# Layer 0 edge aggregation: softmax weights moved from the VectorE one-hot build to a ScalarE row scaling, with a pairwise one-hot built from bfloat16 node numbers

A Trainium2 kernel in raw Bass, reviewed for correctness before it was run.

## The reference

~~~python
import numpy as np
import jax
import jax.numpy as jnp
def _softmax(x, axis=-1):
    return jax.nn.softmax(x, axis=axis)
def _gelu(x):
    return jax.nn.gelu(x, approximate=True)
def _silu(x):
    return jax.nn.silu(x)
def _sigmoid(x):
    return jax.nn.sigmoid(x)
def _layernorm(x, axis=-1, eps=1e-05):
    m = jnp.mean(x, axis=axis, keepdims=True)
    v = jnp.var(x, axis=axis, keepdims=True)
    return (x - m) / jnp.sqrt(v + eps)
def _scatter_add(tgt, idx, src, axis=0):
    return tgt.at[idx].add(src)
def _segment_sum(src, seg, n):
    return jax.ops.segment_sum(src, seg, n)
kernel_name = 'mk_gnn_preln_d4_gnn_r8_8381df'
def setup_inputs(seed: int=0):
    np.random.seed(seed)
    _w = jnp.asarray
    def _rec_inputs():
        import jax
        import jax.numpy as jnp
        _gk = jax.random.key(seed)
        x = -0.000202 + 1 * jax.random.normal(jax.random.fold_in(_gk, 1), (6250, 128), jnp.float32)
        _s = jax.random.randint(jax.random.fold_in(_gk, 2), (100000,), 0, 6250, jnp.int32)
        _d = jax.random.randint(jax.random.fold_in(_gk, 3), (100000,), 0, 6250, jnp.int32)
        _loop = jnp.arange(6250, dtype=jnp.int32)
        src = jnp.concatenate([_s, _d, _loop])
        dst = jnp.concatenate([_d, _s, _loop])
        _o = jnp.argsort(dst, stable=True)
        src = src[_o]
        dst = dst[_o]
        edge_attr_128 = -8.16379e-05 + 0.999858 * jax.random.normal(jax.random.fold_in(_gk, 11), (206250, 128), jnp.float32)
        return (x, src, dst, edge_attr_128)
    x, src, dst, edge_attr_128 = _rec_inputs()
    def _L0_gnn_setup():
        import jax, jax.numpy as jnp
        import numpy as np
        N_NODES = 6250
        N_EDGES = 100000
        DIM = 128
        key = jax.random.key(seed)
        k1, k2, k3, k4, k5, k6 = jax.random.split(key, 6)
        x = jax.random.normal(k1, (N_NODES, DIM), dtype=jnp.float32)
        edge_index = jax.random.randint(k2, (2, N_EDGES), 0, N_NODES, dtype=jnp.int64)
        W_w = jax.random.normal(k3, (DIM, DIM), dtype=jnp.float32) * (1.0 / np.sqrt(DIM))
        W_b = jax.random.normal(k4, (DIM,), dtype=jnp.float32) * 0.01
        a_w = jax.random.normal(k5, (2 * DIM, 1), dtype=jnp.float32) * (1.0 / np.sqrt(2 * DIM))
        a_b = jax.random.normal(k6, (1,), dtype=jnp.float32) * 0.01
        return {'x': x, 'edge_index': edge_index, 'W_w': W_w, 'W_b': W_b, 'a_w': a_w, 'a_b': a_b}
    _L0_gnn_all = _L0_gnn_setup()
    _L0_gnn_in = {k: v for k, v in _L0_gnn_all.items() if k in ('W_w', 'W_b', 'a_w', 'a_b')}
    del _L0_gnn_all
    def _L1_gnn_setup():
        import jax, jax.numpy as jnp
        import numpy as np
        N = 6250
        E = 100000
        D = 128
        H = 128
        LN_EPS = 1e-05
        def _layer_norm(x, gamma, beta):
            mu = jnp.mean(x, axis=-1, keepdims=True)
            var = jnp.mean(jnp.square(x - mu), axis=-1, keepdims=True)
            return (x - mu) * jax.lax.rsqrt(var + LN_EPS) * gamma + beta
        key = jax.random.key(seed)
        ks = jax.random.split(key, 9)
        s_d = 1.0 / np.sqrt(D)
        s_h = 1.0 / np.sqrt(H)
        return {'node_embeddings': jax.random.normal(ks[0], (N, D), dtype=jnp.float32), 'edge_embeddings': jax.random.normal(ks[1], (E, D), dtype=jnp.float32), 'edge_index_list': jax.random.randint(ks[2], (2, E), 0, N, dtype=jnp.int64), 'ln_gamma': jnp.ones((D,), dtype=jnp.float32), 'ln_beta': jnp.zeros((D,), dtype=jnp.float32), 'phi_w1': jax.random.normal(ks[3], (D, H), dtype=jnp.float32) * s_d, 'phi_b1': jnp.zeros((H,), dtype=jnp.float32), 'phi_w2': jax.random.normal(ks[4], (H, D), dtype=jnp.float32) * s_h, 'phi_b2': jnp.zeros((D,), dtype=jnp.float32), 'theta_w': jax.random.normal(ks[5], (D, D), dtype=jnp.float32) * s_d, 'theta_b': jnp.zeros((D,), dtype=jnp.float32)}
    _L1_gnn_all = _L1_gnn_setup()
    _L1_gnn_in = {k: v for k, v in _L1_gnn_all.items() if k in ('ln_gamma', 'ln_beta', 'phi_w1', 'phi_b1', 'phi_w2', 'phi_b2', 'theta_w', 'theta_b')}
    del _L1_gnn_all
    def _L2_gnn_setup():
        import jax, jax.numpy as jnp
        import numpy as np
        N = 12500
        E = 100000
        D = 128
        OUT = 128
        key = jax.random.key(seed)
        k = jax.random.split(key, 6)
        x = jax.random.normal(k[0], (N, D), dtype=jnp.float32)
        edge_index = jax.random.randint(k[1], (2, E), 0, N, dtype=jnp.int64)
        Wl = jax.random.normal(k[2], (D, OUT), dtype=jnp.float32) / np.sqrt(D)
        bl = jax.random.normal(k[3], (OUT,), dtype=jnp.float32) * 0.01
        Wr = jax.random.normal(k[4], (D, OUT), dtype=jnp.float32) / np.sqrt(D)
        br = jax.random.normal(k[5], (OUT,), dtype=jnp.float32) * 0.01
        return {'x': x, 'edge_index': edge_index, 'Wl': Wl, 'bl': bl, 'Wr': Wr, 'br': br}
    _L2_gnn_all = _L2_gnn_setup()
    _L2_gnn_in = {k: v for k, v in _L2_gnn_all.items() if k in ('Wl', 'bl', 'Wr', 'br')}
    del _L2_gnn_all
    def _L3_gnn_setup():
        import jax, jax.numpy as jnp
        import numpy as np
        N = 6250
        E = 100000
        IN = 128
        OUT = 32
        H = 4
        NEG_SLOPE = 0.2
        key = jax.random.key(seed)
        k1, k2, k3, k4, k5 = jax.random.split(key, 5)
        x = jax.random.normal(k1, (N, IN), dtype=jnp.float32)
        edge_index = jax.random.randint(k2, (2, E), 0, N, dtype=jnp.int32)
        W = jax.random.normal(k3, (H * OUT, IN), dtype=jnp.float32) * (1.0 / np.sqrt(IN))
        att_src = jax.random.normal(k4, (1, H, OUT), dtype=jnp.float32) * (1.0 / np.sqrt(OUT))
        att_dst = jax.random.normal(k5, (1, H, OUT), dtype=jnp.float32) * (1.0 / np.sqrt(OUT))
        bias = jnp.zeros((H * OUT,), dtype=jnp.float32)
        return {'x': x, 'edge_index': edge_index, 'W': W, 'att_src': att_src, 'att_dst': att_dst, 'bias': bias}
    _L3_gnn_all = _L3_gnn_setup()
    _L3_gnn_in = {k: v for k, v in _L3_gnn_all.items() if k in ('W', 'att_src', 'att_dst', 'bias')}
    del _L3_gnn_all
    return {'x': x, 'src': src, 'dst': dst, 'edge_attr_128': edge_attr_128, 'L0_gnn_W_w': _L0_gnn_in['W_w'], 'L0_gnn_W_b': _L0_gnn_in['W_b'], 'L0_gnn_a_w': _L0_gnn_in['a_w'], 'L0_gnn_a_b': _L0_gnn_in['a_b'], 'L1_gnn_ln_gamma': _L1_gnn_in['ln_gamma'], 'L1_gnn_ln_beta': _L1_gnn_in['ln_beta'], 'L1_gnn_phi_w1': _L1_gnn_in['phi_w1'], 'L1_gnn_phi_b1': _L1_gnn_in['phi_b1'], 'L1_gnn_phi_w2': _L1_gnn_in['phi_w2'], 'L1_gnn_phi_b2': _L1_gnn_in['phi_b2'], 'L1_gnn_theta_w': _L1_gnn_in['theta_w'], 'L1_gnn_theta_b': _L1_gnn_in['theta_b'], 'L2_gnn_Wl': _L2_gnn_in['Wl'], 'L2_gnn_bl': _L2_gnn_in['bl'], 'L2_gnn_Wr': _L2_gnn_in['Wr'], 'L2_gnn_br': _L2_gnn_in['br'], 'L3_gnn_W': _L3_gnn_in['W'], 'L3_gnn_att_src': _L3_gnn_in['att_src'], 'L3_gnn_att_dst': _L3_gnn_in['att_dst'], 'L3_gnn_bias': _L3_gnn_in['bias']}
def reference(x, src, dst, edge_attr_128, L0_gnn_W_w, L0_gnn_W_b, L0_gnn_a_w, L0_gnn_a_b, L1_gnn_ln_gamma, L1_gnn_ln_beta, L1_gnn_phi_w1, L1_gnn_phi_b1, L1_gnn_phi_w2, L1_gnn_phi_b2, L1_gnn_theta_w, L1_gnn_theta_b, L2_gnn_Wl, L2_gnn_bl, L2_gnn_Wr, L2_gnn_br, L3_gnn_W, L3_gnn_att_src, L3_gnn_att_dst, L3_gnn_bias):
    import jax
    import jax.numpy as jnp
    def _L0_gnn_ref(x, edge_index, W_w, W_b, a_w, a_b):
        import jax, jax.numpy as jnp
        import numpy as np
        N_NODES = 6250
        N_EDGES = 100000
        DIM = 128
        h = x @ W_w + W_b
        row, col = (edge_index[0], edge_index[1])
        a_src, a_dst = (a_w[:DIM], a_w[DIM:])
        e = h[row] @ a_src + h[col] @ a_dst + a_b
        e = jax.nn.leaky_relu(e, negative_slope=0.01)
        attention = jax.nn.softmax(e, axis=0)
        msg = attention * h[col]
        out = jax.ops.segment_sum(msg, row, num_segments=N_NODES)
        return out
    def _L1_gnn_ref(node_embeddings, edge_embeddings, edge_index_list, ln_gamma, ln_beta, phi_w1, phi_b1, phi_w2, phi_b2, theta_w, theta_b):
        import jax, jax.numpy as jnp
        import numpy as np
        N = 6250
        E = 100000
        D = 128
        H = 128
        LN_EPS = 1e-05
        def _layer_norm(x, gamma, beta):
            mu = jnp.mean(x, axis=-1, keepdims=True)
            var = jnp.mean(jnp.square(x - mu), axis=-1, keepdims=True)
            return (x - mu) * jax.lax.rsqrt(var + LN_EPS) * gamma + beta
        silu = jax.nn.silu
        x = _layer_norm(node_embeddings, ln_gamma, ln_beta)
        center = edge_index_list[0]
        neigh = edge_index_list[1]
        x_c = x[center]
        x_n = x[neigh]
        s = edge_embeddings + x_c + x_n
        h = silu(s) @ phi_w1 + phi_b1
        theta_edge = silu(h) @ phi_w2 + phi_b2
        edge_msg = x_n * theta_edge
        agg = jax.ops.segment_sum(edge_msg, center, num_segments=N)
        out = silu(x + agg) @ theta_w + theta_b
        return out
    def _L2_gnn_ref(x, edge_index, Wl, bl, Wr, br):
        import jax, jax.numpy as jnp
        import numpy as np
        N = 12500
        E = 100000
        D = 128
        OUT = 128
        n = x.shape[0]
        tgt = edge_index[0]
        nbr = edge_index[1]
        agg_sum = jax.ops.segment_sum(x[nbr], tgt, num_segments=n)
        deg = jax.ops.segment_sum(jnp.ones((edge_index.shape[1],), x.dtype), tgt, num_segments=n)
        agg = agg_sum / jnp.maximum(deg, 1.0)[:, None]
        out = jax.nn.relu(x @ Wl + bl + agg @ Wr + br)
        norm = jnp.linalg.norm(out, axis=1, keepdims=True) + 1e-06
        return out / norm
    def _L3_gnn_ref(x, edge_index, W, att_src, att_dst, bias):
        import jax, jax.numpy as jnp
        import numpy as np
        N = 6250
        E = 100000
        IN = 128
        OUT = 32
        H = 4
        NEG_SLOPE = 0.2
        loop = jnp.arange(N, dtype=edge_index.dtype)
        src = jnp.concatenate([edge_index[0], loop])
        dst = jnp.concatenate([edge_index[1], loop])
        h = (x @ W.T).reshape(N, H, OUT)
        a_src = (h * att_src).sum(-1)
        a_dst = (h * att_dst).sum(-1)
        alpha = a_src[src] + a_dst[dst]
        alpha = jax.nn.leaky_relu(alpha, NEG_SLOPE)
        amax = jax.ops.segment_max(alpha, dst, num_segments=N)
        ex = jnp.exp(alpha - amax[dst])
        denom = jax.ops.segment_sum(ex, dst, num_segments=N)
        w = ex / denom[dst]
        msg = h[src] * w[:, :, None]
        out = jax.ops.segment_sum(msg, dst, num_segments=N)
        return out.reshape(N, H * OUT) + bias
    edge_index = jnp.stack([src, dst])
    h = jnp.maximum(_layernorm(x, axis=-1), 0.0)
    x = x + _L0_gnn_ref(h, edge_index, L0_gnn_W_w, L0_gnn_W_b, L0_gnn_a_w, L0_gnn_a_b)
    h = jnp.maximum(_layernorm(x, axis=-1), 0.0)
    x = x + _L1_gnn_ref(h, edge_attr_128, edge_index, L1_gnn_ln_gamma, L1_gnn_ln_beta, L1_gnn_phi_w1, L1_gnn_phi_b1, L1_gnn_phi_w2, L1_gnn_phi_b2, L1_gnn_theta_w, L1_gnn_theta_b)
    h = jnp.maximum(_layernorm(x, axis=-1), 0.0)
    x = x + _L2_gnn_ref(h, edge_index, L2_gnn_Wl, L2_gnn_bl, L2_gnn_Wr, L2_gnn_br)
    h = jnp.maximum(_layernorm(x, axis=-1), 0.0)
    x = x + _L3_gnn_ref(h, edge_index, L3_gnn_W, L3_gnn_att_src, L3_gnn_att_dst, L3_gnn_bias)
    return x
_drawn_inputs = setup_inputs
def setup_inputs(seed=0):
    import zlib
    import numpy as np
    out = dict(_drawn_inputs(seed))
    spreads = {'L1_gnn_ln_gamma': (1.0, 0.2),
     'L1_gnn_ln_beta': (0.0, 0.1),
     'L1_gnn_phi_b1': (0.0, 0.1),
     'L1_gnn_phi_b2': (0.0, 0.1),
     'L1_gnn_theta_b': (0.0, 0.351),
     'L3_gnn_bias': (0.0, 0.354)}
    factors = {'L0_gnn_W_w': 8.0,
     'L0_gnn_W_b': 8.0,
     'L0_gnn_a_w': 8.0,
     'L2_gnn_Wl': 3.646,
     'L2_gnn_bl': 8.0,
     'L2_gnn_Wr': 5.027,
     'L2_gnn_br': 8.0,
     'L3_gnn_att_src': 4.364,
     'L3_gnn_att_dst': 8.0}
    for name, (base, spread) in spreads.items():
        noise = np.random.default_rng([zlib.crc32(name.encode()), seed]).standard_normal(out[name].shape)
        drawn = base * np.exp(spread * noise) if base else spread * noise
        out[name] = jnp.asarray(drawn.astype(out[name].dtype))
    for name, factor in factors.items():
        out[name] = (out[name] * factor).astype(out[name].dtype)
    return out
~~~

## The kernel before

This version passed the check below.

Parts that the change does not touch are left out, as marked.

~~~python
import concourse.bass as bass
from concourse import mybir
from contextlib import ExitStack
F32 = mybir.dt.float32
I32 = mybir.dt.int32
BF16 = mybir.dt.bfloat16
ALU = mybir.AluOpType
ACT = mybir.ActivationFunctionType
AX = mybir.AxisListType
ENG = mybir.EngineType
P = 128
N, E, D = 6250, 206250, 128
HEADS, HEAD_DIM = 4, 32
NB = -(-N // P)
NP = NB * P
LAST = N - (NB - 1) * P
DUMMY = NP - 1
HALF = 16
PAIRS = HALF // 2
ET = 1616
E_LAST = E - (P - 1) * ET
NPAIR = -(-((E + NB * (2 * P - 1)) // (2 * P)) // (2 * PAIRS)) * 2 * PAIRS
NT = 2 * NPAIR
NH = NT // HALF
NTX = NT + 4 * HALF
SLOTS = NT * P
W = 132
ROW = D + W
NPX = NTX // 2
QC = NPX // P
UNUSED = NPX - -(-E // (2 * P))
NFILL = NB + UNUSED
NTR = 2 * (NPAIR + UNUSED + NB)
NBLK = NB + 1
EMPTY_DST = NB * P
FAR = -1.0e6
NEG = -1.0e30
BIG = 2.0 ** 100
FENCE = -2.0 ** 126
BY_PAIR = 2 * P + 1
IG = 16
NMEET = 4896
JR = 40
NJ = JR * P
TPP = NTX // P
XW = D + 2
assert NMEET % (3 * IG) == 0 and NMEET >= NTX + (NB - 1) * NB + (IG - 1) * NB and NJ >= NMEET + 2 * IG and NTX % P == 0 and QC * 2 == TPP
LN_EPS = 1e-5
assert (P * ET - E) <= HALF * P and NH % 2 == 0 and NPX % P == 0 and ET * P >= E + 2 * P
BLOCK_RANGE = "block numbers are clamped to 0..NB-1 where they are made"
# ... lines 51 to 54 left out
class PhaseSemaphores:
    def __init__(self, nc):
        self.nc, self.taken = nc, []
    def __call__(self):
        self.taken.append(self.nc.alloc_semaphore(fresh("sem")))
# ... lines 60 to 81 left out
def gnn_kernel(nc, ins, out):
    es = ExitStack()
    sb = lambda shape, dt=F32: es.enter_context(nc.sbuf_tensor(fresh("buf"), shape, dt))
    dram = lambda name, shape, dt=F32: nc.dram_tensor(name, shape, dt).ap()
# ... lines 86 to 104 left out
    with es:
# ... lines 106 to 119 left out
        with nc.sbuf_tensor([1, NPX], I32) as runs, nc.sbuf_tensor([1, 1], I32) as unsorted:
            with nc.sbuf_tensor([P, 3, ET], I32) as ends:
# ... lines 122 to 124 left out
        with nc.sbuf_tensor([P, NB, W], F32) as agg:
# ... lines 126 to 128 left out
        with nc.sbuf_tensor([P, NB, 3, D], BF16) as tab3, nc.sbuf_tensor([P, NPX], F32) as keep:
            l1_nodes(nc, c, ins, qtab[0:1, :], table1, tab3, keep, loc_by_src)
            l1_edges(nc, c, ins, blk_a, table1, rows, tab3, keep, loc_by_src, running)
        with nc.sbuf_tensor([P, NB, W], F32) as agg:
            c["agg"] = agg
            l1_finish(nc, c, ins, table1, running, last_pairs)
            with nc.sbuf_tensor([P, 2, NJ], BF16) as ends_of, nc.sbuf_tensor([1, NJ], I32) as dst_blk, nc.sbuf_tensor([1, NJ // IG], I32) as src_blk:
                l2_lists(nc, c, qtab, tile_rows, starts, meet_rows, ends_of, dst_blk, src_blk)
                with nc.sbuf_tensor([P, NB, 3, XW], BF16) as parts:
# ... lines 138 to 140 left out
        with nc.sbuf_tensor([P, NB, 2 * HEADS], F32) as seg:
            with nc.sbuf_tensor([P, NTX], F32) as final, nc.sbuf_tensor([P, NPX], F32) as fence, nc.sbuf_tensor([P, NPX, HEADS], F32) as adst:
# ... lines 143 to 147 left out
def constants_phase(nc, ins, c):
    x_sb, ident = c["x"], c["ident"]
    with nc.semaphore() as made, nc.semaphore() as loaded, nc.semaphore() as pool_chain, nc.Block() as block:
# ... lines 151 to 179 left out
def rank_phase(nc, c, ins, ends, blk_a, blk_b, last_pairs, last_pairs_b, runs, unsorted, rows, listed, by_loc, no_by_loc, ordered, qtab):
    es = ExitStack()
    sb = lambda shape, dt=F32: es.enter_context(nc.sbuf_tensor(fresh("buf"), shape, dt))
    sem = PhaseSemaphores(nc)
    es.callback(sem.give_back)
    G, BY_ACT = HALF // 2, NBLK // 2
    ones = c["ones"]
    with es:
# ... lines 188 to 202 left out
        ps = es.enter_context(nc.psum_tensor(fresh("psum"), [P, 3, 512], F32))
        psP = es.enter_context(nc.psum_tensor(fresh("psum"), [P, 4, 512], F32))
        marked, placed, place_zero = (sem() for _ in range(3))
        BANK = ET // 4
# ... lines 207 to 211 left out
        with nc.Block() as block:
# ... lines 213 to 432 left out
            def _(dve):
# ... lines 434 to 449 left out
                def count_sources(n):
                    STEP = 5
# ... lines 452 to 550 left out
def spread_phase(nc, ins, c, negm, blk_b, runs, unsorted, rows, listed, ordered, qtab, lists, loc_rows, fences, a_parts):
    es = ExitStack()
    sb = lambda shape, dt=F32: es.enter_context(nc.sbuf_tensor(fresh("buf"), shape, dt))
# ... lines 554 to 556 left out
    WT, G = D + 2, HALF // 2
    SCORE = D + D + 1
    assert NH % R == 0 and R * HALF <= 2 * NB and G * NB <= 512 and PAIRS == 8
    with es:
# ... lines 561 to 572 left out
        psT = es.enter_context(nc.psum_tensor(fresh("psum"), [P, 2, G * P], BF16))
        psX = es.enter_context(nc.psum_tensor(fresh("psum"), [P, 2, 512], F32))
        psS = es.enter_context(nc.psum_tensor(fresh("psum"), [P, 2, 512], F32))
        psM = es.enter_context(nc.psum_tensor(fresh("psum"), [P, 512], F32))
# ... lines 577 to 583 left out
        PLACE, SCORED = 17, 6
        NI = NH // R
# ... lines 586 to 593 left out
        with nc.Block() as block:
# ... lines 595 to 632 left out
            def _(pool):
                nc.gpsimd.iota(slot[:], [[1, 2]], base=0, channel_multiplier=2, allow_small_or_imprecise_dtypes=True)
                nc.gpsimd.iota(numbers[:], [[P, NB]], base=0, channel_multiplier=0, allow_small_or_imprecise_dtypes=True)
                nc.gpsimd.iota(dump[:], [[1, R * HALF]], base=2 * (NPAIR + UNUSED), channel_multiplier=NTR, allow_small_or_imprecise_dtypes=True).then_inc(consts, 1)
                with pool.Fori(0, NH // R) as i:
                    for h in range(R):
# ... lines 639 to 681 left out
            def _(pe):
# ... lines 683 to 685 left out
                pe.sem_inc(scored, 2)
                pe.wait_ge(numbered, 1)
                with pe.Fori(0, NH // R) as i:
                    for h in range(R):
# ... lines 690 to 703 left out
                        def find(g):
# ... lines 705 to 708 left out
                            last.then_inc(scored, 1)
                        pe.wait_ge(hot, n + 1)
                        pe.wait_ge(dst_kept, 2 * n + 1)
                        turn(0, 0, dst_turned)
# ... lines 713 to 746 left out
            def _(dve):
# ... lines 748 to 766 left out
                def find_places(n, h, i):
# ... lines 768 to 783 left out
                    for w in range(2):
                        last = nc.vector.tensor_tensor(sel[:, b, w], bc(iota[:].unsqueeze(1), [P, PAIRS, P, 2]),
                                                       bc(locs[:, b, w, :].rearrange("p (a t) -> p a t", t=2).unsqueeze(2), [P, PAIRS, P, 2]), ALU.is_equal)
                    last.then_inc(hot, 1)
                    lp.link(nc.vector.tensor_copy(node[:], field(1)))
                    lp.link(nc.vector.tensor_tensor(key[:], node[:], field(2).bitcast(F32), ALU.subtract))
# ... lines 790 to 837 left out
def load_order_by_dst(nc, qtab, lists, idx, loc, final, fence):
    with (nc.sbuf_tensor([P, NPX], I32) as pair_blk, nc.semaphore() as loaded, nc.semaphore() as dve_chain, nc.Block() as block):
# ... lines 840 to 853 left out
KB = 7
assert NB % KB == 0
GB = 4
GROUPS = [(first, min(GB, NB - first)) for first in range(0, NB, GB)]
# ... lines 858 to 880 left out
class NodeProduct:
    def __init__(self, es, nc, sb, sem, terms):
        self.terms = terms
        self.hT = sb([P, 2, terms, GB * P])
        self.psT = es.enter_context(nc.psum_tensor(fresh("psum"), [P, 2, terms, 512], F32))
        self.psO = es.enter_context(nc.psum_tensor(fresh("psum"), [P, 2, 512], F32))
        self.transposed, self.turned, self.produced, self.consumed = (sem() for _ in range(4))
def product_tensor(nc, pe, m, ident, ready, blocks, weights):
    for g in range(len(GROUPS) + 1):
        if g < len(GROUPS):
# ... lines 891 to 921 left out
def l0_nodes(nc, c, ins, a_src, a_parts, ends):
    es = ExitStack()
    sb = lambda shape, dt=F32: es.enter_context(nc.sbuf_tensor(fresh("buf"), shape, dt))
    sem = lambda: es.enter_context(nc.semaphore(fresh("sem")))
# ... lines 926 to 986 left out
def half_of(i, h, ahead=0, R=2):
    return i * (R * HALF) + (h + ahead) * HALF
def compared(nc, c, oh, locs, count):
    return nc.vector.tensor_tensor(oh, bc(c["iota"][:].unsqueeze(1), [P, count, P]), bc(locs.unsqueeze(2), [P, count, P]), ALU.is_equal)
def onehot(nc, c, oh, tile0):
    for t in range(HALF):
        last = nc.vector.tensor_scalar(oh[:, t, :], c["iota"][:], c["loc"][:, bass.ds(tile0 + t, 1)], None, ALU.is_equal)
    return last
def gather_half(nc, pool, table, stage, rows, sem, used):
    for t in range(HALF):
        nc.gpsimd.indirect_dma_start(rows[:, t, 0:used], None, table, bass.IndirectOffsetOnAxis(ap=stage[:, t:t + 1], axis=0)).then_inc(sem, 16)
def pair_blocks(nc, engine, blk, i, h, ahead=0, R=2):
    return nc.values_load_multi_w_load_instructions(
        blk[0:1, bass.ds(i * (R * PAIRS) + (h + ahead) * PAIRS, PAIRS)], engines=[engine], min_val=0, max_val=NB - 1,
        skip_runtime_bounds_check_because=BLOCK_RANGE)[1]
def sum_pairs(nc, ps, oh, rows, width):
    for q in range(PAIRS):
        for s in range(2):
            last = nc.tensor.matmul(ps[:, q // 3, (q % 3) * W:(q % 3) * W + width], oh[:, 2 * q + s, :], rows[:, 2 * q + s, 0:width],
                                    start=(s == 0), stop=(s == 1))
    return last
def add_pairs(nc, dve, agg, ps, blocks, width, added, i, h, R=2):
    for q in range(PAIRS):
        dve.wait_ge(added, i * (R * PAIRS) + (h * PAIRS + q + 1))
        a = flat(agg[:, bass.ds(blocks[q], 1), 0:width])
        nc.vector.tensor_tensor(a, a, ps[:, q // 3, (q % 3) * W:(q % 3) * W + width], ALU.add).then_inc(added, 1)
def turn_onehot(nc, c, oh, psT, sg):
    for t in range(4):
        last = nc.tensor.transpose(psT[:, sg % 2, t * P:(t + 1) * P], oh[:, 4 * sg + t, :], c["ident"][:])
    return last
def l0_edges(nc, c, blk, negm, stored):
    es = ExitStack()
    sb = lambda shape, dt=F32: es.enter_context(nc.sbuf_tensor(fresh("buf"), shape, dt))
    sem = PhaseSemaphores(nc)
    es.callback(sem.give_back)
    agg, R = c["agg"], 4
    assert NH % R == 0 and NT + R * HALF <= NTX
    with es:
        rows, oh, p = sb([P, R, HALF, W]), sb([P, 2, HALF, P]), sb([P, 2, HALF])
        psA = es.enter_context(nc.psum_tensor(fresh("psum"), [P, 2, 3, 512], F32))
        cleared, saved, weights, weighed, partly, summed, added = (sem() for _ in range(7))
        got = [sem() for _ in range(R)]
        by_tile = stored.rearrange("(p t) c -> p t c", p=P)
        NI = NH // R
        with nc.Block() as block:
            @block.sync
            def _(sp):
                for s in range(R):
                    sp.dma_start(rows[:, s], by_tile[:, s * HALF:(s + 1) * HALF, D:ROW]).then_inc(got[s], 16)
                with sp.Fori(0, NI) as i:
                    for s in range(R):
                        sp.wait_ge(summed, R * i + (s + 1))
                        sp.wait_ge(saved, R * i + (s + 1))
                        sp.dma_start(rows[:, s], by_tile[:, bass.ds(i * (R * HALF) + (s + R) * HALF, HALF), D:ROW]).then_inc(got[s], 16)
                for s in range(R):
                    sp.wait_ge(got[s], 16 * NI + 16)
            @block.scalar
            def _(act):
                with act.Fori(0, NI) as i:
                    for s in range(R):
                        n = R * i + s
                        act.wait_ge(got[s], 16 * i + 16)
                        act.wait_ge(weighed, n + 1)
                        nc.scalar.activation(p[:, s % 2, :], rows[:, s, :, D + 1:D + 2].rearrange("p t o -> p (t o)"), ACT.Exp, bias=negm).then_inc(weights, 1)
                        tiles = bass.ds(i * (R * HALF) + s * HALF, HALF)
                        nc.scalar.copy(c["loc"][:, tiles].unsqueeze(2), rows[:, s, :, W - 2:W - 1])
                        nc.scalar.copy(c["idx"][:, tiles].unsqueeze(2), rows[:, s, :, W - 1:W].bitcast(I32)).then_inc(saved, 1)
            @block.tensor
            def _(pe):
                with pe.Fori(0, NI) as i:
                    for s in range(R):
                        n = R * i + s
                        pe.wait_ge(weighed, n + 3)
                        pe.wait_ge(added, PAIRS * n + 1)
                        for q in range(PAIRS):
                            for k in range(2):
                                t = 2 * q + k
                                last = nc.tensor.matmul(psA[:, s % 2, q // 3, (q % 3) * W:(q % 3) * W + D + 1], oh[:, s % 2, t, :], rows[:, s, t, 0:D + 1],
                                                        start=(k == 0), stop=(k == 1))
                            if q == 2:
                                last.then_inc(partly, 1)
                        last.then_inc(summed, 1)
            @block.vector
            def _(dve):
                def weigh(n, s, i):
                    dve.wait_ge(weights, n + 1)
                    if not isinstance(n, int) or n >= 2:
                        dve.wait_ge(summed, n - 1)
                    for t in range(HALF):
                        last = nc.vector.tensor_scalar(oh[:, s % 2, t, :], c["iota"][:], rows[:, s, t, W - 2:W - 1], p[:, s % 2, t:t + 1], ALU.is_equal, ALU.mult)
                    last.then_inc(weighed, 1)
                def add(n, s, i):
                    blocks = pair_blocks(nc, ENG.DVE, blk, i, s, 0, R)
                    dve.wait_ge(partly, n + 1)
                    for q in range(PAIRS):
                        if q == 3:
                            dve.wait_ge(summed, n + 1)
                        dve.wait_ge(added, PAIRS * n + (PAIRS + q + 1))
                        a = flat(agg[:, bass.ds(blocks[q], 1), 0:D + 1])
                        nc.vector.tensor_tensor(a, a, psA[:, s % 2, q // 3, (q % 3) * W:(q % 3) * W + D + 1], ALU.add).then_inc(added, 1)
                dve.sem_inc(weighed, 2)
                dve.sem_inc(added, PAIRS)
                nc.vector.memset(agg[:], 0.0).then_inc(added, 1)
                weigh(0, 0, 0)
                weigh(1, 1, 0)
                add(0, 0, 0)
                for s in range(1, R):
                    weigh(s + 1, (s + 1) % R, (s + 1) // R)
                    add(s, s, 0)
                with dve.Fori(1, NI - 1) as i:
                    for s in range(R):
                        weigh(R * i + (s + 1), (s + 1) % R, i)
                        add(R * i + s, s, i)
                for s in range(R):
                    n = NH - R + s
                    if n + 1 < NH:
                        weigh(n + 1, (s + 1) % R, NI - 1)
                    add(n, s, NI - 1)
def l0_finish(nc, c):
    agg, x = c["agg"], c["x"]
    es = ExitStack()
    sb = lambda shape, dt=F32: es.enter_context(nc.sbuf_tensor(fresh("buf"), shape, dt))
    sem = lambda: es.enter_context(nc.semaphore(fresh("sem")))
    with es:
        z, zi = sb([P, 1]), sb([P, 1])
        ps = es.enter_context(nc.psum_tensor(fresh("psum"), [P, 512], F32))
        dve_chain, zed, total = sem(), sem(), sem()
        with nc.Block() as block:
            @block.tensor
            def _(pe):
                pe.wait_ge(zed, 1)
                nc.tensor.matmul(ps[:, 0:1], c["ones"][:], z[:], start=True, stop=True).then_inc(total, 1)
            @block.vector
            def _(dve):
                ch = Chain(dve, dve_chain)
                nc.vector.tensor_reduce(z[:], agg[:, :, D:D + 1], AX.XY, ALU.add).then_inc(zed, 1)
                dve.wait_ge(total, 1)
                ch.link(nc.vector.reciprocal(zi[:], ps[:, 0:1]))
                ch.link(nc.vector.scalar_tensor_tensor(x[:], agg[:, :, 0:D], zi[:], x[:], ALU.mult, ALU.add))
def store_phase(nc, x_sb, out):
    with nc.semaphore() as stored, nc.Block() as block:
        @block.sync
        def _(sp):
            sp.dma_start(out[0:(NB - 1) * P, :].rearrange("(b p) d -> p b d", p=P), x_sb[:, 0:NB - 1, :]).then_inc(stored, 16)
            sp.dma_start(out[(NB - 1) * P:N, :], x_sb[0:LAST, NB - 1, :]).then_inc(stored, 16)
            sp.wait_ge(stored, 32)
def l1_nodes(nc, c, ins, blk_rows, table1, tab3, keep, loc_by_src):
    es = ExitStack()
    sb = lambda shape, dt=F32: es.enter_context(nc.sbuf_tensor(fresh("buf"), shape, dt))
    sem = lambda: es.enter_context(nc.semaphore(fresh("sem")))
    f = c["tab"][:, :, 0:D]
    pairs_of = lambda g: c["loc"][:, g * 2 * P:(g + 1) * 2 * P].rearrange("p (q s) -> p s q", s=2)
    with es:
        tmp, gb, own, again = sb([P, NB, D]), sb([P, 2, D]), NodeStats(sb, sem), NodeStats(sb, sem)
        pair_blk, loc_row = sb([P, NPX], I32), sb([P, QC, 2, P], BF16)
        psL = es.enter_context(nc.psum_tensor(fresh("psum"), [P, 2, 512], F32))
# ... lines 1143 to 1216 left out
TG = 4
BODY = 8
NG = NT // TG
NI = NG // BODY
PG = TG // 2
PB = BODY * PG
assert NG % BODY == 0 and HALF == 4 * TG
def l1_edges(nc, c, ins, blk, table1, stored, tab3, keep, loc_by_src, running):
    es = ExitStack()
    sb = lambda shape, dt=F32: es.enter_context(nc.sbuf_tensor(fresh("buf"), shape, dt))
# ... lines 1227 to 1229 left out
    G = TG * P
# ... lines 1231 to 1234 left out
    with es:
# ... lines 1236 to 1240 left out
        psS = es.enter_context(nc.psum_tensor(fresh("psum"), [P, 2, 512], F32))
        psH = es.enter_context(nc.psum_tensor(fresh("psum"), [P, 1, 512], F32))
        psT = es.enter_context(nc.psum_tensor(fresh("psum"), [P, 2, 512], F32))
        psA = es.enter_context(nc.psum_tensor(fresh("psum"), [P, 2, 512], F32))
# ... lines 1245 to 1248 left out
        SELF = 6
        S_PS, H_PS, THETA, BIASED, SUMMED, ADDED, HALFWAY, KEEP = SELF - 1, SELF, SELF - 2, SELF - 2, SELF - 1, SELF, SELF - 1, 2
# ... lines 1251 to 1260 left out
        with nc.Block() as block:
            @block.sync
            def _(sp):
                def edges_of(half, h):
                    sp.dma_start(ea[:, 4 * h:4 * h + 4].rearrange("p g t d -> p (g t) d"), by_tile[:, bass.ds(half * HALF, HALF), 0:D]).then_inc(edges_got[h], 16)
                def locs_of(half, h):
                    sp.dma_start(locs[:, h], loc_by_src[bass.ds(half * PAIRS, PAIRS), :].rearrange("(o q) k -> o (q k)", o=1).broadcast_to([P, HALF * P])).then_inc(loc_got[h], 16)
                sp.sem_inc(edges_got[1], 16)
                sp.sem_inc(kept[0], 32)
# ... lines 1270 to 1276 left out
                sp.dma_start(b2[:], row_of(ins["L1_gnn_phi_b2"]).broadcast_to([P, D])).then_inc(loaded, 16)
                sp.wait_ge(cleared, 1)
                sp.dma_start(running[:, NPAIR:NPAIR + 1, :], ring[:, PB - 1:PB, :]).then_inc(blank, 16)
                with sp.Fori(0, NI) as i:
                    for h in range(2):
# ... lines 1282 to 1284 left out
                        edges_of(2 * i + (h + 2), h)
                        sp.wait_ge(added, BODY * i + (4 * h + 4 + ADDED))
                        sp.dma_start(running[:, bass.ds(PB * i + PAIRS * h, PAIRS), :], ring[:, PAIRS * h:PAIRS * h + PAIRS, :]).then_inc(kept[h], 16)
                sp.wait_ge(loaded, 64)
# ... lines 1289 to 1294 left out
            def _(pool):
                def gather(i, j, again):
# ... lines 1297 to 1301 left out
                    for t in range(TG):
                        at = 4 * (j % 4) + t
                        nc.gpsimd.indirect_dma_start(xn[:, j, t, :], None, table1, bass.IndirectOffsetOnAxis(ap=stage[:, j // 4, at:at + 1], axis=0)).then_inc(got[j], 16)
                nc.gpsimd.iota(number[:], [[1, 1]], base=0, channel_multiplier=1, allow_small_or_imprecise_dtypes=True).then_inc(numbered, 1)
                for j in range(BODY):
                    gather(0, j, False)
# ... lines 1308 to 1323 left out
            def _(pe):
# ... lines 1325 to 1329 left out
                def step(i, j):
# ... lines 1331 to 1361 left out
                    if inside(i, j, 0):
                        pe.wait_ge(msg_ready, BODY * i + (j + 1))
                        pe.wait_ge(added, BODY * i + (j - 1 + ADDED))
                        for q in range(PG):
                            for k in range(2):
                                t = 2 * q + k
                                last = nc.tensor.matmul(psA[:, j % 2, q * P:(q + 1) * P], oh[:, j, t * P:(t + 1) * P], msg[:, j % 2, t * P:(t + 1) * P],
                                                        start=(k == 0), stop=(k == 1))
                        last.then_inc(summed, 1)
                pe.sem_inc(s_ps, S_PS)
                pe.sem_inc(h_ps, H_PS)
# ... lines 1373 to 1377 left out
            def _(dve):
                held = {}
                def step(i, j):
# ... lines 1381 to 1389 left out
                    if inside(i, j, 5):
                        if g5 % 4 == 0:
                            dve.wait_ge(loc_staged, at)
                        elif inside(i, j, 0):
                            dve.wait_ge(added, at)
                        col = TG * (g5 % 4)
                        compared(nc, c, oh[:, g5].rearrange("p (t k) -> p t k", t=TG), loc_st[:, g5 // 4, col:col + TG], TG).then_inc(hot, 1)
                    if j % 4 == 3 and inside(i, j, 5):
                        h = g5 // 4
                        dve.wait_ge(loc_got[h], half_at)
                        dve.wait_ge(s_ps, at)
                        nc.vector.tensor_scalar(turned[:, h, :], locs[:, h, :], number[:], None, ALU.is_equal).then_inc(turned_hot, 1)
                    if inside(i, j, 4):
                        if g4 % 4 == 0:
                            dve.wait_ge(edges_got[g4 // 4], half_at)
                        dve.wait_ge(got[g4], rows_at)
                        nc.vector.tensor_tensor(ea[:, g4], ea[:, g4], xn[:, g4], ALU.add).then_inc(partial, 1)
                    if j % 4 == 3 and inside(i, j, 4) and inside(i, j, 9):
# ... lines 1408 to 1422 left out
                    if inside(i, j, 0):
# ... lines 1424 to 1427 left out
                        if not inside(i, j, 5) or g5 % 4 == 0:
                            dve.wait_ge(added, at)
                        dve.wait_ge(summed, at)
                        for q in range(PG):
                            p = PG * j + q
                            if q:
                                dve.wait_ge(halfway, at)
                            nc.vector.scalar_tensor_tensor(ring[:, p, :], ring[:, (p - 1) % PB, :], keep_st[:, h, PG * at_half + q:PG * at_half + q + 1],
                                                           psA[:, j % 2, q * P:(q + 1) * P], ALU.mult, ALU.add).then_inc(added if q else halfway, 1)
                dve.sem_inc(biased, BIASED)
                dve.sem_inc(added, ADDED)
# ... lines 1439 to 1442 left out
                nc.vector.tensor_copy(loc_st[:, 0], c["loc"][:, 0:HALF]).then_inc(loc_staged, 4)
                nc.vector.memset(ring[:, PB - 1, :], 0.0).then_inc(cleared, 1)
                dve.wait_ge(loaded, 64)
                dve.wait_ge(numbered, 1)
                dve.wait_ge(blank, 16)
                over_bodies(dve, step, -5)
def l1_finish(nc, c, ins, table1, running, last_pairs):
    es = ExitStack()
    sb = lambda shape, dt=F32: es.enter_context(nc.sbuf_tensor(fresh("buf"), shape, dt))
# ... lines 1452 to 1454 left out
    with es:
# ... lines 1456 to 1459 left out
        EARLY = 4
# ... lines 1461 to 1467 left out
        with nc.Block() as block:
# ... lines 1469 to 1479 left out
            def _(act):
# ... lines 1481 to 1483 left out
                for g, (first, count) in enumerate(GROUPS):
                    act.wait_ge(summed, g + 1)
                    if g >= 2:
                        act.wait_ge(m.transposed, g - 1)
# ... lines 1488 to 1493 left out
            def _(dve):
# ... lines 1495 to 1497 left out
                for first, count in GROUPS:
                    for chunk in range(first // KB, (first + count - 1) // KB + 1):
                        dve.wait_ge(fetched[chunk], 16 * KB)
                    nc.vector.tensor_tensor(tab[:, first:first + count, 0:D], tab[:, first:first + count, 0:D], agg[:, first:first + count, 0:D], ALU.add).then_inc(summed, 1)
                dve.wait_ge(based, 1)
                product_vector(nc, dve, m, lambda g, first, count, ps: nc.vector.tensor_tensor(
                    x[:, first:first + count, :], x[:, first:first + count, :], ps, ALU.add))
def l2_lists(nc, c, qtab, tile_rows, starts, meet_rows, ends_of, dst_blk, src_blk):
    es = ExitStack()
    sb = lambda shape, dt=F32: es.enter_context(nc.sbuf_tensor(fresh("buf"), shape, dt))
    sem = PhaseSemaphores(nc)
    es.callback(sem.give_back)
    KG = 10
    assert JR % (2 * KG) == 0 and KG % 2 == 0
    with es:
# ... lines 1513 to 1525 left out
        psL = es.enter_context(nc.psum_tensor(fresh("psum"), [P, 2, 512], F32))
        psB = es.enter_context(nc.psum_tensor(fresh("psum"), [P, 512], F32))
# ... lines 1528 to 1532 left out
        with nc.Block() as block:
# ... lines 1534 to 1550 left out
            def _(pool):
# ... lines 1552 to 1566 left out
                for k in range(JR):
                    nc.gpsimd.indirect_dma_start(gath(k).rearrange("p k e -> p (k e)"), None, tile_rows, bass.IndirectOffsetOnAxis(ap=tile_of[:, k:k + 1], axis=0)).then_inc(got[k // KG], 16)
            @block.scalar
            def _(act):
# ... lines 1571 to 1609 left out
            def _(dve):
# ... lines 1611 to 1676 left out
                for g in range(JR // KG):
                    dve.wait_ge(got[g], 16 * KG)
                    part = gath(g * KG, KG)[:, :, 0:P]
                    nc.vector.tensor_tensor(part, part, bc(lift_of[:, g * KG:(g + 1) * KG].unsqueeze(2), [P, KG, P]), ALU.subtract).then_inc(lowered, 1)
def l2_nodes(nc, c, parts):
    es = ExitStack()
    sb = lambda shape, dt=F32: es.enter_context(nc.sbuf_tensor(fresh("buf"), shape, dt))
    sem = lambda: es.enter_context(nc.semaphore(fresh("sem")))
# ... lines 1685 to 1721 left out
def l2_edges(nc, c, ends_of, dst_blk, src_blk, parts):
    es = ExitStack()
    sb = lambda shape, dt=F32: es.enter_context(nc.sbuf_tensor(fresh("buf"), shape, dt))
# ... lines 1725 to 1727 left out
    U, H, R = IG, IG // 2, 3
    with es:
# ... lines 1730 to 1732 left out
        psM = es.enter_context(nc.psum_tensor(fresh("psum"), [P, 2, H, P], F32))
        psO = es.enter_context(nc.psum_tensor(fresh("psum"), [P, R, 512], F32))
        numbered, hot, built, moved, summed, joined, added = (sem() for _ in range(7))
        with nc.Block() as block:
            @block.scalar
            def _(act):
                act.sem_inc(moved, 2)
                with act.Fori(0, NMEET // (R * U)) as i:
                    for h in range(2 * R):
                        g = 2 * R * i + h
                        act.wait_ge(built, g + 1)
                        act.wait_ge(summed, g + 1)
                        nc.scalar.copy(meets[:, h % 2].rearrange("p a k -> p (a k)"), psM[:, h % 2].rearrange("p a k -> p (a k)")).then_inc(moved, 1)
            @block.tensor
            def _(pe):
                def build(g, h, u):
                    if h % 2 == 0:
                        pe.wait_ge(hot, u + 1)
                    pe.wait_ge(moved, g + 1)
                    b = (h // 2) % R
# ... lines 1753 to 1756 left out
                def apply(g, h, u, i):
# ... lines 1758 to 1763 left out
                    for k in range(H):
                        last = nc.tensor.matmul(psO[:, h // 2, 0:3 * XW], meets[:, h % 2, k, :], parts[:, bass.ds(blocks[k], 1), :, :].rearrange("p b w d -> p (b w d)"),
                                                start=(h % 2 == 0 and k == 0), stop=(h % 2 == 1 and k == H - 1))
                    last.then_inc(summed, 1)
                pe.sem_inc(summed, 2)
                build(0, 0, 0)
# ... lines 1770 to 1775 left out
            def _(dve):
                def hot_of(b, at):
                    for to, w in ((hot_dst, 0), (hot_src, 1)):
                        last = nc.vector.tensor_tensor(to[:, b], bc(iota[:].unsqueeze(1), [P, U // 2, P, 2]),
                                                       bc(ends_of[:, w, at].rearrange("p (a t) -> p a t", t=2).unsqueeze(2), [P, U // 2, P, 2]), ALU.is_equal)
                    last.then_inc(hot, 1)
                dve.sem_inc(added, 1)
                dve.sem_inc(joined, R)
                nc.vector.memset(agg[:], 0.0).then_inc(added, 1)
                nc.vector.tensor_copy(iota[:], bc(c["iota"][:].unsqueeze(2), [P, P, 2])).then_inc(numbered, 1)
                dve.wait_ge(numbered, 1)
                hot_of(0, slice(0, U))
                hot_of(1, slice(U, 2 * U))
                with dve.Fori(0, NMEET // (R * U)) as i:
# ... lines 1790 to 1792 left out
                    for h in range(R):
                        u = R * i + h
                        dve.wait_ge(built, 2 * u)
                        hot_of((h + 2) % R, bass.ds(R * U * i + U * (h + 2), U))
                        dve.wait_ge(summed, 2 * u + 4)
                        nc.vector.tensor_reduce(sums[:, h, :], psO[:, h, 0:3 * XW].rearrange("p (w d) -> p d w", w=3), AX.X, ALU.add).then_inc(joined, 1)
                        dve.wait_ge(joined, u + 1 + R)
                        dve.wait_ge(added, u + 2)
                        a = flat(agg[:, bass.ds(blocks[h], 1), 0:D + 1])
                        nc.vector.tensor_tensor(a, a, sums[:, h, 0:D + 1], ALU.add).then_inc(added, 1)
def l2_finish(nc, c, ins):
    es = ExitStack()
    sb = lambda shape, dt=F32: es.enter_context(nc.sbuf_tensor(fresh("buf"), shape, dt))
    sem = lambda: es.enter_context(nc.semaphore(fresh("sem")))
# ... lines 1807 to 1850 left out
SLOPE = 0.2
HW = HEAD_DIM + 1
# ... lines 1853 to 1859 left out
def l3_nodes(nc, c, ins, seg, adst, blk_rows):
    es = ExitStack()
    sb = lambda shape, dt=F32: es.enter_context(nc.sbuf_tensor(fresh("buf"), shape, dt))
    sem = lambda: es.enter_context(nc.semaphore(fresh("sem")))
    tab = c["tab"]
    with es:
        tmp, st, m, hs = sb([P, NB, D]), NodeStats(sb, sem), NodeProduct(es, nc, sb, sem, 1), sb([P, 2, GB, D])
        w, wT, att, low = sb([D, D]), sb([D, D]), sb([P, 2, D]), sb([1, W])
        psW = es.enter_context(nc.psum_tensor(fresh("psum"), [P, 512], F32))
        psD = es.enter_context(nc.psum_tensor(fresh("psum"), [P, 2, 512], F32))
# ... lines 1870 to 1872 left out
        NC_ = NPX // 2
        with nc.Block() as block:
# ... lines 1875 to 1886 left out
            def _(pool):
                nc.gpsimd.iota(number[:], [[1, 1]], base=0, channel_multiplier=1, allow_small_or_imprecise_dtypes=True).then_inc(numbered, 1)
                pool.wait_ge(numbered, 1)
                pool.wait_ge(blocks_in, 16)
                nc.gpsimd.tensor_copy(is_block[:], of_block[:]).then_inc(numbered, 1)
                pool.wait_ge(numbered, 2)
                nc.gpsimd.tensor_scalar(is_block[:], is_block[:], number[:], None, ALU.is_equal).then_inc(matched, 1)
            @block.scalar
            def _(act):
# ... lines 1896 to 1951 left out
WR = W + HEADS
def l3_edges(nc, c, adst, final, fence, loc_rows, fences, running3):
    es = ExitStack()
    sb = lambda shape, dt=F32: es.enter_context(nc.sbuf_tensor(fresh("buf"), shape, dt))
    sem = PhaseSemaphores(nc)
    es.callback(sem.give_back)
    S, R = 2 * HEADS, 4
    K = PAIRS * HEADS
    SEL = HEADS + 1
    assert NH % R == 0 and (NH + R) * PAIRS <= NPX
    with es:
# ... lines 1963 to 1970 left out
        psA = es.enter_context(nc.psum_tensor(fresh("psum"), [P, 3, 512], F32))
        psE_ = es.enter_context(nc.psum_tensor(fresh("psum"), [P, 512], F32))
        psS_ = es.enter_context(nc.psum_tensor(fresh("psum"), [P, 512], F32))
        psP = es.enter_context(nc.psum_tensor(fresh("psum"), [P, 512], F32))
        psB = es.enter_context(nc.psum_tensor(fresh("psum"), [P, 512], F32))
        psV = es.enter_context(nc.psum_tensor(fresh("psum"), [P, 512], F32))
# ... lines 1977 to 1986 left out
        C = 3
# ... lines 1988 to 2002 left out
        with nc.Block() as block:
            @block.sync
            def _(sp):
                def loc_of(half, s):
                    sp.dma_start(locs[:, s % 2], loc_rows[bass.ds(half * PAIRS, PAIRS), :].rearrange("(o q) k -> o (q k)", o=1).broadcast_to([P, HALF * P])).then_inc(loc_got[s], 16)
                def marks_of(half, s):
                    sp.dma_start(marks[:, s], fences[bass.ds(half * PAIRS, PAIRS), :].unsqueeze(1).broadcast_to([PAIRS, HEADS, BY_PAIR])).then_inc(mark_got[s], 16)
# ... lines 2010 to 2017 left out
                for s in range(2):
                    loc_of(s, s)
                sp.wait_ge(cleared, 1)
                sp.dma_start(running3[:, NPAIR:NPAIR + 1, :], ring[:, 2 * PAIRS - 1:2 * PAIRS, :]).then_inc(blank, 16)
                sp.wait_ge(blank, 16)
                sp.sem_inc(blanked, 1)
                with sp.Fori(0, NH // R) as i:
                    for h in range(R):
# ... lines 2026 to 2028 left out
                        marks_of(R * i + (h + R), h)
                        sp.wait_ge(added[PAIRS - 1], R * i + (h + 1 + C))
                        sp.dma_start(running3[:, bass.ds(R * PAIRS * i + PAIRS * h, PAIRS), :], ring[:, PAIRS * (h % 2):PAIRS * (h % 2) + PAIRS, :]).then_inc(kept[h], 16)
                for s in range(R):
# ... lines 2033 to 2036 left out
            def _(pool):
                nc.gpsimd.iota(number[:], [[1, 1]], base=0, channel_multiplier=1, allow_small_or_imprecise_dtypes=True).then_inc(numbered, 1)
                for h in range(R):
                    pool.wait_ge(staged, h + 1)
                    pool.sem_inc(gathering, 1)
                    gather_half(nc, pool, c["table"], stage[:, h], rows[:, h], got[h], W)
                with pool.Fori(1, NH // R) as i:
                    for h in range(R):
                        pool.wait_ge(staged, R * i + (h + 1))
                        pool.wait_ge(summed[2], R * i + (h + 1 - R + C - 1))
                        pool.sem_inc(gathering, 1)
                        gather_half(nc, pool, c["table"], stage[:, h], rows[:, h], got[h], W)
            @block.scalar
            def _(act):
                def step(i, h):
                    at = at_half(act, i, h)
                    if inside(i, h, 0):
                        act.wait_ge(zed, at)
                        act.wait_ge(added[PAIRS - 1], at)
                        nc.scalar.activation(share.rearrange("p t h o -> p t (h o)"), z[:], ACT.Exp).then_inc(weights, 1)
                        nc.scalar.activation(scores_of(rows[:, h]), z[:], ACT.Exp).then_inc(columns, 1)
                    if inside(i, h, 2):
# ... lines 2059 to 2229 left out
def l3_finish(nc, c, ins, seg, running3, last_pairs):
    x, tab = c["x"], c["tab"]
    es = ExitStack()
    sb = lambda shape, dt=F32: es.enter_context(nc.sbuf_tensor(fresh("buf"), shape, dt))
    sem = lambda: es.enter_context(nc.semaphore(fresh("sem")))
    with es:
# ... lines 2236 to 2239 left out
        EARLY = 4 * KB
# ... lines 2241 to 2284 left out
_INS = ["x", "src", "dst", "edge_attr_128", "L0_gnn_W_w", "L0_gnn_W_b", "L0_gnn_a_w", "L0_gnn_a_b", "L1_gnn_ln_gamma",
# ... lines 2286 to 2288 left out
def kernel(**inputs):
# ... lines 2290 to 2294 left out
    for name in _INS:
        a = np.ascontiguousarray(inputs[name])
        arrays[f"in_{name}"] = a
        aps[name] = nc.dram_tensor(f"in_{name}", a.shape, mybir.dt.from_np(a.dtype), kind="ExternalInput").ap()
    out = nc.dram_tensor("out_x", (N, D), F32, kind="ExternalOutput").ap()
# ... lines 2300 to 2303 left out
~~~

## The change

The edge phase of layer 0 sums attention-weighted rows into node blocks by one-hot matmuls. The change takes the weight out of the one-hot: ScalarE scales each fetched row in place by its `exp` weight, while VectorE builds a plain 0/1 one-hot for a whole half with one `tensor_tensor` comparison of bfloat16 node numbers. Sixteen `tensor_scalar` instructions per half on VectorE become a small copy and one comparison. New semaphores `picked`, `hot` and `numbered` order the pieces, and `weighed` now counts scaled halves on ScalarE.

~~~diff
--- before.py
+++ after.py
@@ -1021,11 +1021,12 @@
     es.callback(sem.give_back)
     agg, R = c["agg"], 4
     assert NH % R == 0 and NT + R * HALF <= NTX
     with es:
-        rows, oh, p = sb([P, R, HALF, W]), sb([P, 2, HALF, P]), sb([P, 2, HALF])
+        rows, oh, p = sb([P, R, HALF, W]), sb([P, 2, PAIRS, P, 2]), sb([P, 2, HALF])
+        iota, locs = sb([P, P, 2], BF16), sb([P, 2, HALF], BF16)
         psA = es.enter_context(nc.psum_tensor(fresh("psum"), [P, 2, 3, 512], F32))
-        cleared, saved, weights, weighed, partly, summed, added = (sem() for _ in range(7))
+        cleared, numbered, saved, weights, weighed, picked, hot, partly, summed, added = (sem() for _ in range(10))
         got = [sem() for _ in range(R)]
         by_tile = stored.rearrange("(p t) c -> p t c", p=P)
         NI = NH // R
         with nc.Block() as block:
@@ -1045,37 +1046,42 @@
                 with act.Fori(0, NI) as i:
                     for s in range(R):
                         n = R * i + s
                         act.wait_ge(got[s], 16 * i + 16)
-                        act.wait_ge(weighed, n + 1)
                         nc.scalar.activation(p[:, s % 2, :], rows[:, s, :, D + 1:D + 2].rearrange("p t o -> p (t o)"), ACT.Exp, bias=negm).then_inc(weights, 1)
                         tiles = bass.ds(i * (R * HALF) + s * HALF, HALF)
                         nc.scalar.copy(c["loc"][:, tiles].unsqueeze(2), rows[:, s, :, W - 2:W - 1])
                         nc.scalar.copy(c["idx"][:, tiles].unsqueeze(2), rows[:, s, :, W - 1:W].bitcast(I32)).then_inc(saved, 1)
+                        act.wait_ge(weights, n + 1)
+                        for t in range(HALF):
+                            last = nc.scalar.activation(rows[:, s, t, 0:D + 1], rows[:, s, t, 0:D + 1], ACT.Copy, scale=p[:, s % 2, t:t + 1])
+                        last.then_inc(weighed, 1)
             @block.tensor
             def _(pe):
                 with pe.Fori(0, NI) as i:
                     for s in range(R):
                         n = R * i + s
-                        pe.wait_ge(weighed, n + 3)
+                        pe.wait_ge(weighed, n + 1)
+                        pe.wait_ge(hot, n + 1)
                         pe.wait_ge(added, PAIRS * n + 1)
                         for q in range(PAIRS):
                             for k in range(2):
                                 t = 2 * q + k
-                                last = nc.tensor.matmul(psA[:, s % 2, q // 3, (q % 3) * W:(q % 3) * W + D + 1], oh[:, s % 2, t, :], rows[:, s, t, 0:D + 1],
+                                last = nc.tensor.matmul(psA[:, s % 2, q // 3, (q % 3) * W:(q % 3) * W + D + 1], oh[:, s % 2, q, :, k], rows[:, s, t, 0:D + 1],
                                                         start=(k == 0), stop=(k == 1))
                             if q == 2:
                                 last.then_inc(partly, 1)
                         last.then_inc(summed, 1)
             @block.vector
             def _(dve):
                 def weigh(n, s, i):
-                    dve.wait_ge(weights, n + 1)
+                    dve.wait_ge(got[s], 16 * i + 16)
+                    nc.vector.tensor_copy(locs[:, s % 2, :].unsqueeze(2), rows[:, s, :, W - 2:W - 1]).then_inc(picked, 1)
                     if not isinstance(n, int) or n >= 2:
                         dve.wait_ge(summed, n - 1)
-                    for t in range(HALF):
-                        last = nc.vector.tensor_scalar(oh[:, s % 2, t, :], c["iota"][:], rows[:, s, t, W - 2:W - 1], p[:, s % 2, t:t + 1], ALU.is_equal, ALU.mult)
-                    last.then_inc(weighed, 1)
+                    dve.wait_ge(picked, n + 1)
+                    nc.vector.tensor_tensor(oh[:, s % 2], bc(iota[:].unsqueeze(1), [P, PAIRS, P, 2]),
+                                            bc(locs[:, s % 2, :].rearrange("p (a t) -> p a t", t=2).unsqueeze(2), [P, PAIRS, P, 2]), ALU.is_equal).then_inc(hot, 1)
                 def add(n, s, i):
                     blocks = pair_blocks(nc, ENG.DVE, blk, i, s, 0, R)
                     dve.wait_ge(partly, n + 1)
                     for q in range(PAIRS):
@@ -1083,9 +1089,10 @@
                             dve.wait_ge(summed, n + 1)
                         dve.wait_ge(added, PAIRS * n + (PAIRS + q + 1))
                         a = flat(agg[:, bass.ds(blocks[q], 1), 0:D + 1])
                         nc.vector.tensor_tensor(a, a, psA[:, s % 2, q // 3, (q % 3) * W:(q % 3) * W + D + 1], ALU.add).then_inc(added, 1)
-                dve.sem_inc(weighed, 2)
+                nc.vector.tensor_copy(iota[:], bc(c["iota"][:].unsqueeze(2), [P, P, 2])).then_inc(numbered, 1)
+                dve.wait_ge(numbered, 1)
                 dve.sem_inc(added, PAIRS)
                 nc.vector.memset(agg[:], 0.0).then_inc(added, 1)
                 weigh(0, 0, 0)
                 weigh(1, 1, 0)
@@ -1094,9 +1101,9 @@
                     weigh(s + 1, (s + 1) % R, (s + 1) // R)
                     add(s, s, 0)
                 with dve.Fori(1, NI - 1) as i:
                     for s in range(R):
-                        weigh(R * i + (s + 1), (s + 1) % R, i)
+                        weigh(R * i + (s + 1), (s + 1) % R, i + (s + 1) // R)
                         add(R * i + s, s, i)
                 for s in range(R):
                     n = NH - R + s
                     if n + 1 < NH:
~~~

## The check

The check is the build for the chip, then a run in the instruction-level simulator with its race detector on. The run must end, and the outputs must be finite and agree with the reference within bounds. The ways it can end:

A. it passes
B. a data race: two accesses to the same memory (SBUF, PSUM or DRAM) that nothing orders, a PSUM bank conflict among them
C. a semaphore race: a wait that different increments can meet, or an increment or clear that is not ordered with a wait and can change what the wait sees
D. deadlock or hang: instructions wait on each other for ever, whether the build finds the cycle, the simulator stops, or the run times out
E. NaN or inf turns up in an output or on the way
F. wrong values: finite, but they differ from the reference by more than the check allows
G. a read of memory that was never written or still holds another tile's data, or an access out of bounds
H. the build refuses the kernel: no space, an operand or instruction that the hardware rules do not allow, or a check of the builder such as low-precision accumulation
I. the chip stops the program with an error

## The review, before the run

Constants: NPAIR = 864, NT = 1728, NH = 108, R = 4, NI = 27, NTX = 1792.

**`rows` slots.** DMA writes them. ScalarE reads columns 129 to 131 and rewrites 0 to 128, VectorE reads column 130, and PE reads 0 to 128. The reload waits on `summed` and `saved` at n+1. `summed` n+1 follows PE's waits `weighed, n + 1` and `hot, n + 1`. `hot` follows `picked, n + 1`, so the VectorE read has finished; `weighed` covers all sixteen scalings. `saved` covers the `loc` and `idx` copies. Closed.

**ScalarE write beside VectorE read.** Nothing orders the in-place scaling against `tensor_copy(locs..., rows[:, s, :, W - 2:W - 1])`. The bytes are disjoint: each 528-byte row is written at 0..515 and read at 520..523. A detector working on bounding ranges would object, but one following real addresses would not. This place deserves the least trust.

**`got[s]` on VectorE.** The third argument of `weigh` now matters.
- The prologue calls `weigh(4, 0, 1)`, waiting for 32.
- The loop passes `i + (s + 1) // R`, so slot 0 of the next trip waits for 16(i+1)+16.
- The last loop trip, i = 25, covers half 104 with index 26. The tail covers slots 1 to 3 with NI-1 = 26.

No wait is one load early. The next load of a slot needs that half's `summed`, which comes after this wait, so no later increment can satisfy it.

**`p`.** ScalarE is now writer and reader. The scaling waits for `weights, n + 1`. Exp n overwrites the slot that the scalings of n-2 read. The wait for `weights` n in half n-1 is met by an Exp issued after those scalings on the same in-order engine. Dropping the old `weighed` wait is therefore safe.

**`locs` and `oh`.** Copy n overwrites what comparison n-2 read. Copy n-1 was issued after that comparison, and its completion was awaited through `picked, n`. `oh[:, s % 2]` is rewritten after `summed, n - 1`, when matmuls n-2 are done. `iota` is ready after `numbered, 1`.

**Counts.** `weighed`, `hot` and `picked` each rise once per half, 108 in all. PE's change from n+3 to n+1 matches the removal of `sem_inc(weighed, 2)`. `added` starts at 8, plus one for the memset. Half n waits for 8n+1, so adds through n-2 are done and the `psA` half is free. This part is unchanged.

**Deadlock.** VectorE runs weigh(n+1) before add(n). Weigh(n+1) needs a load gated by `summed` n-2, and `summed` n. PE half n-1 needs ScalarE's scalings of half n-1 and, from VectorE, only adds through n-3 and the one-hot n-1, both earlier in VectorE's order. ScalarE waits only on loads and itself. No cycle.

**Shapes and build.** `oh` keeps its 16384 bytes per partition; the two bfloat16 buffers add 576. PSUM stays at six banks. The 4-D broadcast comparison has the same form as `hot_of` in `l2_edges`. PE reads `oh[:, s % 2, q, :, k]`, a 128-column float32 operand with step 2; row 2q+k matches the `(a t)` split of `locs`. Both matmul operands stay float32. A `[P,1]` pointer scale on an ACTIVATE is allowed by the Trainium skill's page "ScalarE: Activation LUTs", which also says cheap functions such as copy sit in every table set. A builder restriction on this operand form is a small residual risk.

**Numerics.** Node numbers 0 to 127 are exact in bfloat16. The scaled range `0:D + 1` includes column D, so the denominator is still the sum of weights. Columns 129 to 131 are untouched. Filler rows had to be finite before, since 0 times them was summed, and `p` had to be finite too. Their product is finite unless it overflows, and the maximum-shifted weights make that remote.

Chances: A 88%, B 4%, C 1%, D 1%, E 1%, F 2%, G 1%, H 2%, I 0%.

Forecast: A

## The result

The version passed the check. It also gave the right result on a Trainium2 chip.

## An earlier try

An earlier version of this change failed with a data race:

~~~text
RaceCondition: Single-core race (core 0)
READ(buf_190) without proper synchronization with prior op WRITE(buf_190) that updates sem_206 to 48, but this READ only waited on sem_206 >= 32 since its last clear or decrement (948 increments before that are not counted). The prior op is SDMA packets on HWDGE queue of SP (qSPDynamicHW) engines 0,1,2,3,4,5,6,7,8,9,10,11,12,13,14,15 (#1907 on engine 0).
Prior Instruction I-6332 :  SP DMACopy out=[dt.float32@buf_190_set:[[8448, 128], [132, 16], [1, 132]], R64[SP_bcreg0_lo:SP_bcreg0_hi]] in=[dt.float32@edge_rows_by_src_set:R[SP_tmp_6330][[521560, 128], [260, 16], [1, 132]], R64[SP_bcreg0_lo:SP_bcreg0_hi]] queue=qSPDynamicHW mode=Copy oob_is_err=True cce_op=AluOpType.bypass single_packet=False ant_dge_precooked=True  update:S[sem_206]+=16
Current Instruction I-7345 : DVE TensorCopy wait:S[sem_206]>=R[DVE_tmp_6996] out=[dt.bfloat16@buf_194_set:[[32, 128], [1, 16]]] in=[dt.float32@buf_190_set+130:[[8448, 128], [132, 16]]]  update:S[sem_201]++1
~~~

From that version to this one:

~~~diff
--- before.py
+++ after.py
@@ -1096,19 +1096,19 @@
                 nc.vector.memset(agg[:], 0.0).then_inc(added, 1)
                 weigh(0, 0, 0)
                 weigh(1, 1, 0)
                 add(0, 0, 0)
                 for s in range(1, R):
                     weigh(s + 1, (s + 1) % R, (s + 1) // R)
                     add(s, s, 0)
                 with dve.Fori(1, NI - 1) as i:
                     for s in range(R):
-                        weigh(R * i + (s + 1), (s + 1) % R, i)
+                        weigh(R * i + (s + 1), (s + 1) % R, i + (s + 1) // R)
                         add(R * i + s, s, i)
                 for s in range(R):
                     n = NH - R + s
                     if n + 1 < NH:
                         weigh(n + 1, (s + 1) % R, NI - 1)
                     add(n, s, NI - 1)
 def l0_finish(nc, c):
     agg, x = c["agg"], c["x"]
     es = ExitStack()
~~~

## Which parts matter

Each of these was run through the same check:

- the change without its part at lines 1054 to 1059 (from `@block.tensor`) of the kernel before: failed with a data race ("RaceCondition: Single-core race (core 0) / WRITE(buf_192) without proper synchronization with prior op WRITE(buf_192) which is Activation instruction #1440, but this WRITE is only synchronized with Activation instructions through #1439. / Prior Instruction I-6390 : ACT Activation wait:S[sem_206]>=R[Activation_tmp_6387] out=[dt.float32@buf_192_set:[[32, 128], [1, 16]]] in=[dt.float32@buf_190_set+129:[[8448, 128], [132, 16]], dt.float32@buf_9_set:[[49, 128], [1, 1]], 1, 0] func=ActivationFunctionType.Exp  update:S[sem_199]++1")
- the change without its part at lines 1072 to 1077 (from `dve.wait_ge(weights, n + 1)`) of the kernel before: was refused by the build ("AssertionError: tensor_scalar free size mismatch: AP[0] has 256 elements per partition, AP[1] has 128 elements per partition /   line 127, in gnn_kernel: l0_edges(nc, c, blk_a, negm, rows) /   line 1074, in l0_edges: @block.vector")
- the change without its part at lines 1087 to 1098 (from `dve.sem_inc(weighed, 2)`) of the kernel before: read memory that it had not written, or went out of bounds ("RuntimeError: Attempt to read data for sbuf tensor buf_193 (id: 111) accessed memory that's potentially conflicting with /   - buf_120 (line 553, ")

## Why

**The wait for the load on VectorE.** The old `weigh` never used its third argument. VectorE waited on `weights`, so ScalarE's wait on `got[s]` covered the load. The new body waits itself with `dve.wait_ge(got[s], 16 * i + 16)`, so the argument must be the trip to which the slot's half belongs. Slot 0 receives half 0 at 16, half 4 at 32 and half 8 at 48. In the first trip of VectorE's loop, i = 1, the call with s = 3 handles half 8 in slot 0. `i + (s + 1) // R` is 2 there, so the wait is for 48.

The earlier try passed plain `i` and waited for 32, which half 4's load already satisfies. Its report has the same numbers: the load raises `sem_206` to 48, and a DVE TensorCopy from column 130 into the bfloat16 buffer waited for 32. The only difference between that try and this version is this argument, so this point is settled.

**The slots of `p`.** The old `act.wait_ge(weighed, n + 1)` kept ScalarE behind VectorE's use of `p`. ScalarE is now writer and reader, and `act.wait_ge(weights, n + 1)` does two jobs. It makes the Exp result complete before it is read as `scale=p[:, s % 2, t:t + 1]`. Carried from half n-1, it also orders Exp n after all ScalarE work issued before Exp n-1.

The run without lines 1054 to 1059 lacked this wait, the scaling loop and PE's two new waits. It failed on `buf_192`, which by its shape and writer is `p`, on an Exp write not ordered against an earlier Exp write. Program order on ScalarE was therefore not accepted as enough. That run does not separate the wait from the scaling.

**`iota`.** The comparison reads a new bfloat16 tensor, written by the `tensor_copy` that raises `numbered` and awaited by `dve.wait_ge(numbered, 1)`. The run without lines 1087 to 1098 read `buf_193`, the fourth buffer allocated, which is `iota`, before any write. That part also holds the removal of `sem_inc(weighed, 2)` and the index change, so the run says nothing about those two.

**`weighed` against `hot`.** PE now waits for both at n + 1, and the head start of 2 on `weighed` is gone. Had it stayed, PE's waits on `weighed` for halves 0 and 1 would have been met before any row was scaled. Not run by itself.

**Reload of `rows`.** SP waits on `summed` and `saved`. `summed` follows PE's waits on `weighed` (the scalings) and `hot`. `hot` comes after `dve.wait_ge(picked, n + 1)`, so the VectorE read is finished too.

**Disjoint columns.** ScalarE writes columns 0 to 128 of a row while VectorE may be reading column 130. No semaphore orders the two and none is needed; the passing race check raised no objection.

**Layout and numbers.** `oh[:, s % 2, q, :, k]` picks tile 2q + k, as the `(a t)` split of `locs` lays it out. Keeping the old `tensor_scalar` loop with the new shape was refused: 256 elements against 128. Node numbers 0 to 127 are exact in bfloat16. `0:D + 1` scales column D with the rest, so `l0_finish` still sums the weights for its divisor. Leaving column D out would have given a wrong divisor; not run.

The margin by which the outputs agree, and any gain in time, are not shown.

## On a chip

The version also gave the right result on a Trainium2 chip, but one right run does not show that every ordering holds under other timings. The Trainium skill's page "VectorE: DVE Perf Modes" reports that, with no semaphore in between, a ScalarE accumulator output used as the next operation's scale is read stale; the Exp result used as `scale` is a similar hand-over, with two copies issued in between, and `act.wait_ge(weights, n + 1)` in the code stands there.

## The review in hindsight

The forecast was right. The deciding step was the paragraph on `got[s]`, which noticed that "The third argument of `weigh` now matters" and counted prologue, loop and tail against the loads. The earlier try failed on exactly that argument.

The ranking of risk did not match the runs. The review gave the least trust to the scaling beside the VectorE read, although its own byte counts (0..515 against 520..523) already showed them apart; its doubt was whether the detector compares bounding ranges. The failures came elsewhere, among them the earlier try at the load index and, on `p`, the run without the part that holds the `weights` wait.

On the reuse of a `p` slot, the review argued only that a new Exp must follow the scalings that read the slot. The run with that part left out reported a different pair, one Exp write over an earlier Exp write. The same wait closes both, so the conclusion stood.

## What to carry to other kernels

When a function starts to use an argument it used to ignore, recheck every call site, above all calls that run ahead of the loop index and wrap to the next trip. Write out the semaphore value after each load of one slot and compare it with the wait of the half that reads the slot. When work moves onto one engine, give its reuse of a small buffer a completion wait: the race detector did not accept program order on that engine as enough.
